# A change to a kernel

A Trainium2 kernel in Tile for eight cores. Each change is traced through the code before it is run; then its result is given, and at the end why.

## The inputs

From the reference program:

~~~python
kernel_name = 'mk_conv_attn_hybrid_d2_conv_nhwc128_90e233'
def setup_float32(seed: int = 0):
    np.random.seed(seed)
    _w = jnp.asarray
    def _rec_inputs():
        import jax
        import jax.numpy as jnp
        _gk = jax.random.key(0)
        x = -0.0005207 + 1.001 * jax.random.normal(jax.random.fold_in(_gk, 1), (4, 32, 128, 128), jnp.float32)
        return x
    x = _rec_inputs()
    def _L0_conv_setup():
        import jax, jax.numpy as jnp
        import numpy as np
        R = 2
        key = jax.random.key(0)
        k1, k2 = jax.random.split(key)
        x = jax.random.normal(k1, (4, 32, 128, 128), dtype=jnp.float32)
        gamma = jax.random.normal(k2, (1,), dtype=jnp.float32)
        return {'x': x, 'gamma': gamma}
    _L0_conv_all = _L0_conv_setup()
    _L0_conv_in = {k: v for k, v in _L0_conv_all.items() if k in ('gamma', )}
    del _L0_conv_all
    def _L1_attn_setup():
        import jax, jax.numpy as jnp
        import numpy as np
        B, N, D = (8, 8192, 128)
        H, KQ = (8, 64)
        key = jax.random.key(0)
        k1, k2, k3, k4 = jax.random.split(key, 4)
        std = 0.02
        x = jax.random.normal(k1, (B, N, D), dtype=jnp.float32)
        Wk = jax.random.normal(k2, (H, KQ, D), dtype=jnp.float32) * std
        Wq = jax.random.normal(k3, (H, KQ, D), dtype=jnp.float32) * std
        Wv = jax.random.normal(k4, (H, D, D), dtype=jnp.float32) * std
        return {'x': x, 'Wk': Wk, 'Wq': Wq, 'Wv': Wv}
    _L1_attn_all = _L1_attn_setup()
    _L1_attn_in = {k: v for k, v in _L1_attn_all.items() if k in ('Wk', 'Wq', 'Wv', )}
    del _L1_attn_all
    def _L1_ffn_setup():
        import jax, jax.numpy as jnp
        import numpy as np
        B, N, D, C, E, K = (8, 8192, 128, 128, 8, 2)
        key = jax.random.key(0)
        k0, k1, k2 = jax.random.split(key, 3)
        x = jax.random.normal(k0, (B, N, D), dtype=jnp.float32)
        router_w = jax.random.normal(k1, (D, E), dtype=jnp.float32) * 0.05
        router_b = jnp.zeros((E,), dtype=jnp.float32)
        expert_w = jax.random.normal(k2, (E, D, C), dtype=jnp.float32) * (1.0 / np.sqrt(D))
        expert_b = jnp.zeros((E, C), dtype=jnp.float32)
        return {'x': x, 'router_w': router_w, 'router_b': router_b, 'expert_w': expert_w, 'expert_b': expert_b}
    _L1_ffn_all = _L1_ffn_setup()
    _L1_ffn_in = {k: v for k, v in _L1_ffn_all.items() if k in ('router_w', 'router_b', 'expert_w', 'expert_b', )}
    del _L1_ffn_all
    return {
        "x": x,
        "L0_conv_gamma": _L0_conv_in["gamma"],
        "L1_attn_Wk": _L1_attn_in["Wk"],
        "L1_attn_Wq": _L1_attn_in["Wq"],
        "L1_attn_Wv": _L1_attn_in["Wv"],
        "L1_ffn_router_w": _L1_ffn_in["router_w"],
        "L1_ffn_router_b": _L1_ffn_in["router_b"],
        "L1_ffn_expert_w": _L1_ffn_in["expert_w"],
        "L1_ffn_expert_b": _L1_ffn_in["expert_b"],
    }
def setup_inputs():
    return {k: jnp.asarray(v).astype(jnp.bfloat16) for k, v in setup_float32(0).items()}
~~~

## The kernel

This version passes the check below.

~~~python
from concourse import mybir, bass
from concourse.masks import make_identity
from concourse.replica_groups import get_cc_xor_peer_info
ACT = mybir.ActivationFunctionType
ALU = mybir.AluOpType
AX = mybir.AxisListType
ET = mybir.EngineType
f32 = mybir.dt.float32
bf16 = mybir.dt.bfloat16
N_ARMS = 512
CHUNKS = [(0, 4), (4, 4), (8, 4), (12, 2), (14, 2)]
def input_shard_spec():
    return {"x": (("core_a", "core_b"), None, "hbm", None)}
def peer(arm, xor):
    return get_cc_xor_peer_info(arm.logical, xor, node_id_4=arm.node_id_4)
def kernel(tc, ins, outs):
    nc = tc.nc
    out = outs[0]
    x = ins["x"]
    with (
        tc.manual_schedule(engines={ET.PE, ET.Activation, ET.DVE, ET.SP, ET.Pool}),
        tc.sbuf_pool(name="sb", bufs=1) as sb,
        tc.sbuf_pool(name="wk", bufs=4) as wk,
    ):
        T = sb.tile([128, 16, 128], bf16, name="T")
        xs = x[0].rearrange("c (hb k) w -> hb c (k w)", hb=4)
        Tf = T[:].rearrange("p k w -> p (k w)")
        for j in range(4):
            (nc.sync, nc.scalar)[j % 2].dma_start(out=Tf[:, j * 512:j * 512 + 512], in_=xs[:, :, j * 512:j * 512 + 512])
        nc.scalar.preload_act_table_set("natural_log_exp_and_others")
        gam = sb.tile([128, 1], bf16, name="gam")
        wq = sb.tile([128, 4, 128], bf16, name="wq")
        wk_ = sb.tile([128, 4, 128], bf16, name="wk_")
        wv = sb.tile([128, 8, 128], bf16, name="wv")
        we = sb.tile([128, 8, 128], bf16, name="we")
        wr = sb.tile([128, 8], bf16, name="wr")
        rb = sb.tile([128, 8], bf16, name="rb")
        kb = sb.tile([32, 4, 128], bf16, name="kb")
        xres = sb.tile([128, 2, 8, 128], bf16, name="xres")
        ident = sb.tile([128, 128], bf16, name="ident")
        make_identity(nc, ident[:])
        nc.gpsimd.memset(kb[:], 0.0)
        qT = sb.tile([128, 16, 130], bf16, name="qT")
        qTp = sb.tile([128, 16, 130], bf16, name="qTp")
        qn = sb.tile([128, 16, 128], bf16, name="qn")
        qnp = sb.tile([128, 16, 128], bf16, name="qnp")
        nc.gpsimd.memset(qT[:, :, 128:130], 1.0)
        onesb = sb.tile([128, 1], bf16, name="onesb")
        nc.vector.memset(onesb[:], 1.0)
        mone = sb.tile([128, 1], f32, name="mone")
        nc.vector.memset(mone[:], -1.0)
        epsc = sb.tile([128, 1], f32, name="epsc")
        nc.vector.memset(epsc[:], 1e-5)
        cmat = sb.tile([128, 128], bf16, name="cmat")
        gamf = sb.tile([128, 1], f32, name="gamf")
        rbf = sb.tile([128, 8], f32, name="rbf")
        def late_loads():
            nc.sync.dma_start(out=gam[:], in_=ins["L0_conv_gamma"][:].unsqueeze(0).broadcast_to([128, 1]))
            nc.sync.dma_start(out=wq[:], in_=ins["L1_attn_Wq"][:].rearrange("(j a) k d -> (a k) j d", a=2))
            nc.sync.dma_start(out=wk_[:], in_=ins["L1_attn_Wk"][:].rearrange("(j a) k d -> (a k) j d", a=2))
            nc.sync.dma_start(out=wv[:], in_=ins["L1_attn_Wv"][:].rearrange("h e d -> e h d"))
            nc.sync.dma_start(out=we[:], in_=ins["L1_ffn_expert_w"][:].rearrange("e d c -> d e c"))
            nc.sync.dma_start(out=wr[:], in_=ins["L1_ffn_router_w"][:, :])
            nc.sync.dma_start(out=rb[:], in_=ins["L1_ffn_router_b"][:].unsqueeze(0).broadcast_to([128, 8]))
            for k in range(4):
                nc.sync.dma_start(out=kb[k * 8:(k + 1) * 8, k, :], in_=ins["L1_ffn_expert_b"][:, :])
            xr = x[0].rearrange("c (e f h r) w -> e f r c h w", e=2, f=2, r=2)
            for e in range(2):
                for f in range(2):
                    for r in range(2):
                        p0 = f * 64 + r * 32
                        nc.sync.dma_start(out=xres[p0:p0 + 32, e], in_=xr[e, f, r])
        Mpeer = sb.tile([128, 128], bf16, name="Mpeer")
        every = sb.tile([128, 8, 16, 128], bf16, name="every")
        Mb = sb.tile([128, 128], bf16, name="Mb")
        T1p = sb.tile([128, 8, 4, 256], bf16, name="T1p")
        mine = sb.tile([128, 16, 128], bf16, name="mine")
        x1 = sb.tile([128, 2, 8, 128], bf16, name="x1")
        x1s = sb.tile([128, 2, 8, 128], bf16, name="x1s")
        x1sT = sb.tile([128, 2048], bf16, name="x1sT")
        idv = ident[:].rearrange("p (f r c) -> p f r c", f=2, r=2)
        def tokcols(t, e, h):
            return t.rearrange("p (h r e f c) -> p h e f r c", h=2, r=2, e=2, f=2, c=32)[:, h, e]
        with tc.collective(
            replica_groups=[list(range(8))],
            shared_outs=[qnp[:], qTp[:], Mpeer[:], T1p[:], every[:]],
            sems=4 + len(CHUNKS),
        ) as cc:
            st = sb.tile([128, 6, 16], f32, name="st")
            mv = sb.tile([128, 16], f32, name="mv")
            dm = sb.tile([128, 16], f32, name="dm")
            rstd = sb.tile([128, 16], f32, name="rstd")
            def gv(t, A, h):
                if A == 0:
                    return t.rearrange("p (e a g) -> p a e g", e=2, a=2)[:, 0]
                return t.rearrange("p (e a q h) -> p a h e q", e=2, a=2, q=2)[:, 1, h]
            def slots(A, h, xp):
                r = []
                for q in range(2):
                    for e in range(2):
                        for g in ((0, 1) if A == 0 else (h,)):
                            src = None
                            if xp is not None:
                                src = xp[q][:, e, g, :] if A == 0 else xp[h, q][:, e, :]
                            r.append((e, 4 * A + 2 * q + g, src))
                return r
            def ln_stats(A, h, xp):
                for e, s, src in slots(A, h, xp):
                    nc.vector.bn_stats(st[:, :, e * 8 + s], src)
            def ln_agg(A, h):
                mvv, dmv = gv(mv[:], A, h), gv(dm[:], A, h)
                nc.vector.tensor_tensor(dmv, gv(st[:, 1], A, h), gv(st[:, 4], A, h), ALU.subtract)
                nc.vector.tensor_tensor(mvv, gv(st[:, 2], A, h), gv(st[:, 5], A, h), ALU.add)
                nc.vector.tensor_tensor(dmv, dmv, dmv, ALU.mult)
                nc.vector.scalar_tensor_tensor(mvv, dmv, 32.0, mvv, ALU.mult, ALU.add)
            def ln_rstd(A, h):
                mvv = gv(mv[:], A, h)
                nc.scalar.activation(mvv, mvv, ACT.Ln, scale=1.0 / 128, bias=epsc[:])
                nc.scalar.activation(gv(rstd[:], A, h), mvv, ACT.Exp, scale=-0.5)
            def ln_apply(A, h, xp, n_act):
                sl = slots(A, h, xp)
                for i, (e, s, src) in enumerate(sl):
                    if src is None:
                        src = x1[:, e, s, :]
                    r = rstd[:, e * 8 + s:e * 8 + s + 1]
                    if i < len(sl) - n_act:
                        nc.vector.tensor_scalar(x1s[:, e, s, :], src, r, None, ALU.mult)
                    else:
                        nc.scalar.activation(x1s[:, e, s, :], src, ACT.Copy, scale=r)
            def xt_pe(A, tp):
                for q in range(2):
                    for e in range(2):
                        for h in range(2):
                            nc.tensor.transpose(tokcols(tp[:, q * 512:(q + 1) * 512], e, h), x1s[:, e, 4 * A + 2 * q + h, :], ident[:])
            with (
                tc.sbuf_pool(name="sa", bufs=1) as sa,
                tc.sbuf_pool(name="sp", bufs=4) as sp,
                tc.psum_pool(name="pa", bufs=4) as pa,
            ):
                pS_ctx = tc.psum_pool(name="pS", bufs=2)
                pS = pS_ctx.__enter__()
                def bank(name, dt=f32):
                    return pa.tile([128, 512 if dt == f32 else 1024], dt, name=name, tag="a")
                Tv = T[:].rearrange("p (q h r) (w s) -> p q r s h w", q=4, h=2, r=2, s=2)
                d2 = sb.tile([128, 16], f32, name="d2")
                ri = sb.tile([128, 16], f32, name="ri")
                qs = sa.tile([128, 16, 128], bf16, name="qs")
                tps, tns = {}, {}
                def pos_pe(q):
                    tp = bank(f"tp{q}", bf16)
                    for rr in range(4):
                        for h in range(2):
                            nc.tensor.transpose(tp[h * 64:(h + 1) * 64, rr * 128:(rr + 1) * 128],
                                                Tv[:, q, rr % 2, rr // 2, h], ident[:])
                    tps[q] = tp
                def pos_evac(q):
                    nc.vector.tensor_copy(qT[:, q * 4:q * 4 + 4, 0:128].rearrange("p b (r c) -> p b r c", r=4),
                                          tps[q][:, 0:512].rearrange("p (r b c) -> p b r c", r=4, b=4))
                def pos_sq(q, act):
                    for b in range(4):
                        t = q * 4 + b
                        jk = sp.tile([128, 128], bf16, name=f"jk{t}", tag="jk")
                        if b % 2 == 0 or not act:
                            nc.vector.tensor_tensor_reduce(out=jk[:], in0=qT[:, t, 0:128], in1=qT[:, t, 0:128], op0=ALU.mult,
                                                           op1=ALU.add, scale=1.0, scalar=0.0, accum_out=d2[:, t:t + 1])
                        else:
                            nc.scalar.activation(jk[:], qT[:, t, 0:128], ACT.Square, accum_out=d2[:, t:t + 1])
                def pos_ri(q):
                    g = slice(q * 4, q * 4 + 4)
                    nc.scalar.activation(ri[:, g], d2[:, g], ACT.Ln)
                    nc.scalar.activation(ri[:, g], ri[:, g], ACT.Exp, scale=-0.5)
                def pos_scale(q, act):
                    for b in range(4):
                        t = q * 4 + b
                        if b % 2 == 0 or not act:
                            nc.vector.tensor_scalar(qs[:, t, :], qT[:, t, 0:128], ri[:, t:t + 1], None, ALU.mult)
                        else:
                            nc.scalar.activation(qs[:, t, :], qT[:, t, 0:128], ACT.Copy, scale=ri[:, t:t + 1])
                def pos_tn(q):
                    tn = bank(f"tn{q}", bf16)
                    for b in range(4):
                        nc.tensor.transpose(tn[:, b * 128:(b + 1) * 128], qs[:, q * 4 + b, :], ident[:])
                    tns[q] = tn
                def pos_out(q, act=False):
                    dst = qn[:, q * 4:q * 4 + 4, :].rearrange("p a b -> p (a b)")
                    if act:
                        nc.scalar.copy(dst, tns[q][:, 0:512])
                    else:
                        nc.vector.tensor_copy(dst, tns[q][:, 0:512])
                for q in range(4):
                    pos_pe(q)
                pos_evac(0)
                pos_sq(0, True)
                pos_evac(1)
                pos_ri(0)
                pos_sq(1, True)
                pos_scale(0, True)
                pos_tn(0)
                pos_ri(1)
                pos_scale(1, True)
                pos_out(0)
                pos_tn(1)
                pos_out(1)
                pos_evac(2)
                pos_evac(3)
                late_loads()
                own = [0, 1, 2, 3, 8, 4, 9, 5, 10, 6, 11, 7, 12, 13, 14, 15]
                halves = [[("o", t) for t in own] + [("p", t) for t in range(8, 16)] + [("p", t) for t in range(8)],
                          [("o", t) for t in range(8, 16)] + [("p", t) for t in range(8, 16)]]
                steps = [(A, k) for A in range(2) for k in halves[A]]
                Ss = {}
                qB = qn[:, 8:16, :].rearrange("p a (i x) -> p i a x", i=4)
                T1o = sa.tile([128, 8, 4, 256], bf16, name="T1o")
                T1x = sa.tile([128, 8, 4, 256], bf16, name="T1x")
                PBo = sa.tile([128, 8, 4, 256], bf16, name="PBo")
                PBp = sa.tile([128, 8, 4, 256], bf16, name="PBp")
                def score(i):
                    A, (src, t) = steps[i]
                    Sp = pS.tile([128, 1024], f32, name=f"S{i}", tag="S")
                    kt = qn[:, t, :] if src == "o" else qnp[:, t, :]
                    for j in range(2):
                        if A == 0:
                            rhs = qn[:, j * 4:j * 4 + 4, :].rearrange("p a b -> p (a b)")
                        else:
                            rhs = qB[:, 2 * j:2 * j + 2]
                        nc.tensor.matmul(Sp[:, j * 512:(j + 1) * 512], kt, rhs, start=True, stop=True)
                    Ss[i] = Sp
                def mirror(PT, src, a):
                    T1 = T1o if src == "o" else T1x
                    dst = T1[:].rearrange("p b j (a x) -> p a (b j) x", a=8)[:, a]
                    nc.vector.transpose(out=dst, in_=PT[:].rearrange("p (m y) -> p m y", y=32))
                def spread(T1, PB):
                    for i in range(4):
                        for j in range(4):
                            nc.sync.dma_start(out=PB[j * 32:(j + 1) * 32, :, i, :], in_=T1[i * 32:(i + 1) * 32, :, j, :])
                def exchange_p():
                    for arm in tc.SwitchCoreId([ET.Pool], n=N_ARMS):
                        p = peer(arm, 1)
                        cc.remote_dma(T1p[:], T1x[:], remote_sem=cc.sems[3], pid=p.peer_pid,
                                      routing_id=p.peer_routing_id, dma_engine_mask=p.peer_dma_mask)
                    cc.wait_inc(cc.sems[3], 16, acquire=[T1p[:]])
                    spread(T1p, PBp)
                def exchange():
                    for arm in tc.SwitchCoreId([ET.Pool], n=N_ARMS):
                        p = peer(arm, 1)
                        cc.remote_dma(qnp[:], qn[:], remote_sem=cc.sems[0], pid=p.peer_pid,
                                      routing_id=p.peer_routing_id, dma_engine_mask=p.peer_dma_mask)
                        cc.remote_dma(qTp[:], qT[:], remote_sem=cc.sems[1], pid=p.peer_pid,
                                      routing_id=p.peer_routing_id, dma_engine_mask=p.peer_dma_mask)
                    cc.wait_inc(cc.sems[0], 16, acquire=[qnp[:]])
                    cc.wait_inc(cc.sems[1], 16, acquire=[qTp[:]])
                Wd = {}
                def center(w, n):
                    s = sb.tile([128, n], f32, name=f"cs_{w.name}")
                    nc.vector.tensor_reduce(s[:], w[:], AX.X, ALU.add)
                    nc.vector.tensor_scalar(s[:], s[:], 1.0 / 128, None, ALU.mult)
                    o = sb.tile([128, n, 128], bf16, name=f"c_{w.name}")
                    nc.vector.tensor_tensor(o[:], w[:], s[:].unsqueeze(2).broadcast_to([128, n, 128]), ALU.subtract)
                    return o
                AT = sb.tile([128, 8, 128], bf16, name="AT")
                WvT = sb.tile([128, 1024], bf16, name="WvT")
                Wc = sb.tile([128, 1024], bf16, name="Wc")
                Rx = sb.tile([128, 9], bf16, name="Rx")
                def w_center():
                    nc.vector.tensor_scalar(cmat[:], ident[:], -1.0 / 128, None, ALU.add)
                    nc.vector.tensor_copy(gamf[:], gam[:])
                    nc.vector.tensor_copy(rbf[:], rb[:])
                    Wd["q"], Wd["k"], Wd["v"] = center(wq, 4), center(wk_, 4), center(wv, 8)
                def w_at(h2):
                    ps = bank(f"at{h2}")
                    for i in range(4):
                        pr = slice(64 * h2, 64 * h2 + 64)
                        nc.tensor.matmul(ps[:, i * 128:(i + 1) * 128], Wd["k"][pr, i, :], Wd["q"][pr, i, :], start=True, stop=True)
                    nc.vector.tensor_copy(AT[:, h2 * 4:h2 * 4 + 4, :].rearrange("p a b -> p (a b)"), ps[:])
                def w_vt():
                    ps = bank("wvt", bf16)
                    for h in range(8):
                        nc.tensor.transpose(ps[:, h * 128:(h + 1) * 128], Wd["v"][:, h, :], ident[:])
                    nc.vector.tensor_copy(WvT[:], ps[:])
                def w_c(j):
                    ps = bank(f"wc{j}")
                    nc.tensor.matmul(ps[:], cmat[:], we[:].rearrange("p e c -> p (e c)")[:, j * 512:(j + 1) * 512], start=True, stop=True)
                    nc.vector.tensor_copy(Wc[:, j * 512:(j + 1) * 512], ps[:])
                def w_r():
                    ps = bank("wr_")
                    nc.tensor.matmul(ps[:, 0:8], cmat[:], wr[:], start=True, stop=True)
                    nc.vector.tensor_copy(Rx[:, 0:8], ps[:, 0:8])
                    nc.vector.tensor_copy(Rx[:, 8:9], onesb[:])
                xqs = {}
                def post_scale(A, banks):
                    w = 3 - A
                    if A not in xqs:
                        xqs[A] = (sb.tile([128, 8, 128], bf16, name=f"xq{A}"), sb.tile([128, 8], f32, name=f"rc{A}"))
                    xq, rc = xqs[A]
                    av = [a[:, 0:390].rearrange("p (a b) -> p a b", b=130) for a in accs[A]]
                    us = [(j, slice(w * j, min(w * j + w, 8)), min(w, 8 - w * j)) for j in banks]
                    for j, u, n in us:
                        nc.vector.reciprocal(rc[:, u], av[j][:, 0:n, 128])
                    u = slice(us[0][1].start, us[-1][1].stop)
                    nc.vector.tensor_scalar(rc[:, u], rc[:, u], gamf[:], None, ALU.mult)
                    for j, u, n in us:
                        nc.vector.tensor_tensor(xq[:, u, :], av[j][:, 0:n, 0:128],
                                                rc[:, u].unsqueeze(2).broadcast_to([128, n, 128]), ALU.mult)
                def post_a(xp):
                    for q in range(2):
                        nc.tensor.matmul(xp[q], ident[:], xres[:, :, 2 * q:2 * q + 2, :], start=True, stop=False)
                    for q in range(2):
                        for hq in range(4):
                            f = hq % 2
                            for s_ in range(2):
                                o = xp[q][f * 64:f * 64 + 64, hq // 2].rearrange("p h (w s) -> p s (h w)", s=2)[:, s_]
                                nc.tensor.matmul(o, xqs[0][0][:, q * 4 + hq, s_ * 64:s_ * 64 + 64], ident[:],
                                                 start=False, stop=(hq >= 2 and s_ == 1))
                def post_b_res(xp, h):
                    for q in range(2):
                        nc.tensor.matmul(xp[h, q], ident[:], xres[:, :, 4 + 2 * q + h, :], start=(h == 1 or q == 0), stop=False)
                def post_b(xp, i):
                    h, v = i // 2, i % 2
                    idx = ident[:].rearrange("p (e f x) -> p f e x", e=2, f=2)
                    for q in range(2):
                        for f in range(2):
                            for s_ in range(2):
                                o = xp[h, q][f * 64:f * 64 + 64].rearrange("p e (v x s) -> p v s e x", v=2, s=2)[:, v, s_]
                                nc.tensor.matmul(o, xqs[1][0][:, 2 * i + q, s_ * 64:s_ * 64 + 64], idx[:, f],
                                                 start=False, stop=(v == 1 and s_ == 1 and (q == 1 or h == 1)))
                fill = {
                    0: [lambda: pos_sq(2, False), lambda: pos_ri(2)],
                    1: [lambda: pos_scale(2, False), lambda: pos_sq(3, False), lambda: pos_ri(3)],
                    2: [lambda: pos_tn(2), lambda: pos_out(2), lambda: pos_scale(3, False)],
                    4: [lambda: pos_tn(3), lambda: pos_out(3), exchange],
                    18: [lambda: spread(T1o, PBo)],
                    24: [exchange_p, w_center],
                    27: [lambda: w_c(0)], 28: [lambda: w_c(1), w_r], 29: [lambda: w_at(0)], 30: [lambda: w_at(1), w_vt],
                }
                accs = {}
                score(0)
                score(1)
                def av_mm(A, u, lhsT, V, first, last):
                    w = 3 - A
                    nc.tensor.matmul(accs[A][u // w][:, (u % w) * 130:(u % w) * 130 + 129], lhsT, V,
                                     start=(first and u % w == 0), stop=(last and (u % w == w - 1 or u == 7)))
                def vals(src, t):
                    return qT[:, t, 0:129] if src == "o" else qTp[:, t, 0:129]
                for i, (A, (src, t)) in enumerate(steps):
                    first = i in (0, 32)
                    if first:
                        accs[A] = [bank(f"av{A}_{j}") for j in range(3 + A)]
                    PT = sp.tile([128, 1024], bf16, name=f"PT{i}", tag="PT", bufs=6)
                    nc.scalar.activation(PT[:], Ss.pop(i)[:], ACT.Exp, bias=mone[:])
                    if A == 0 and t >= 8:
                        mirror(PT, src, t - 8)
                    for fn in fill.get(i, []):
                        fn()
                    if i + 2 < len(steps):
                        score(i + 2)
                    for u in range(8):
                        av_mm(A, u, PT[:, u * 128:(u + 1) * 128], vals(src, t), first, i == 31)
                    if i == 31:
                        post_scale(0, (0, 1, 2))
                def mirrored(i):
                    for src, PB in (("o", PBo), ("p", PBp)):
                        for t in range(8):
                            for v in range(2):
                                av_mm(1, 2 * i + v, PB[:, t, i, v * 128:(v + 1) * 128], vals(src, t), False, src == "p" and t == 7)
                pS_ctx.__exit__(None, None, None)
                with tc.psum_pool(name="pX", bufs=4) as pX:
                    def xbank(name):
                        return pX.tile([128, 512], f32, name=name, tag="x")
                    def v4(t):
                        return t[:].rearrange("p (e h w) -> p e h w", e=2, h=2)
                    xpA = [v4(xbank(f"xpA{q}")) for q in range(2)]
                    mirrored(0)
                    post_a(xpA)
                    for q in range(2):
                        nc.scalar.copy(x1[:, :, 2 * q:2 * q + 2, :], xpA[q])
                    post_scale(1, (0,))
                    ln_stats(0, 0, xpA)
                    ln_agg(0, 0)
                    ln_rstd(0, 0)
                    mirrored(1)
                    post_scale(1, (1,))
                    ln_apply(0, 0, None, 0)
                    b0 = v4(xbank("xpB0"))
                    xpB = {(0, q): b0[:, q] for q in range(2)}
                    post_b_res(xpB, 0)
                    post_b(xpB, 0)
                    for q in range(2):
                        xpB[1, q] = v4(xbank(f"xpB1{q}"))[:, 0]
                    G = xbank("G")
                    def gram(A, h):
                        sl = slots(A, h, None)
                        for n, (e, sg, _) in enumerate(sl):
                            t = x1s[:, e, sg, :]
                            nc.tensor.matmul(G[:, 0:128], t, t, start=(A == 0 and n == 0), stop=(A == 1 and h == 1 and n == 3))
                    def post_evac(h):
                        for q in range(2):
                            nc.scalar.copy(x1[:, :, 4 + 2 * q + h, :], xpB[h, q])
                    mirrored(2)
                    post_b(xpB, 1)
                    post_scale(1, (2,))
                    ln_stats(1, 0, xpB)
                    ln_agg(1, 0)
                    ln_rstd(1, 0)
                    ln_apply(1, 0, xpB, 4)
                    post_b_res(xpB, 1)
                    post_b(xpB, 2)
                    mirrored(3)
                    post_scale(1, (3,))
                    gram(0, 0)
                    gram(1, 0)
                    post_b(xpB, 3)
                    ln_stats(1, 1, xpB)
                    ln_agg(1, 1)
                    post_evac(0)
                    ln_rstd(1, 1)
                    ln_apply(1, 1, xpB, 2)
                    gram(1, 1)
                    Gb = sb.tile([128, 128], bf16, name="Gb")
                    nc.vector.tensor_copy(Gb[:], G[:, 0:128])
                    post_evac(1)
            with (
                tc.sbuf_pool(name="sq", bufs=1) as sq,
                tc.psum_pool(name="pk", bufs=2) as pk,
                tc.psum_pool(name="py", bufs=4) as py,
                tc.psum_pool(name="po", bufs=2) as po,
            ):
                def small(name, dt=f32):
                    return pk.tile([128, 512 if dt == f32 else 1024], dt, name=name, tag="k")
                def ybank(name):
                    return py.tile([128, 512], f32, name=name, tag="y")
                Ub = sq.tile([128, 1024], bf16, name="Ub")
                xtA = small("xtA", bf16)
                xt_pe(0, xtA)
                for j in range(2):
                    ps = ybank(f"U{j}")
                    nc.tensor.matmul(ps[:], Gb[:], WvT[:, j * 512:(j + 1) * 512], start=True, stop=True)
                    if j == 0:
                        nc.vector.tensor_copy(Ub[:, 0:512], ps[:])
                    else:
                        nc.scalar.copy(Ub[:, 512:1024], ps[:])
                xtB = small("xtB", bf16)
                xt_pe(1, xtB)
                for q in range(2):
                    nc.scalar.copy(x1sT[:, q * 512:(q + 1) * 512], xtA[:, q * 512:(q + 1) * 512])
                Mp = small("Mp")
                for h in range(8):
                    nc.tensor.matmul(Mp[:, 0:128], AT[:, (h % 2) * 4 + h // 2, :], Ub[:, h * 128:(h + 1) * 128], start=(h == 0), stop=(h == 7))
                nc.vector.tensor_copy(Mb[:], Mp[:, 0:128])
                for arm in tc.SwitchCoreId([ET.Pool], n=N_ARMS):
                    p = peer(arm, 1)
                    cc.remote_dma(Mpeer[:], Mb[:], remote_sem=cc.sems[2], pid=p.peer_pid,
                                  routing_id=p.peer_routing_id, dma_engine_mask=p.peer_dma_mask)
                cc.wait_inc(cc.sems[2], 16, acquire=[Mpeer[:]])
                nc.vector.tensor_copy(x1sT[:, 1024:1536], xtB[:, 0:512])
                nc.vector.tensor_copy(x1sT[:, 1536:2048], xtB[:, 512:1024])
                t2T = sq.tile([128, 16, 128], bf16, name="t2T")
                sqT = sq.tile([128, 16, 128], bf16, name="sqT")
                tps = []
                for j in range(4):
                    A, q = j // 2, j % 2
                    tp = ybank(f"t2p{j}")
                    tps.append(tp)
                    n = 0
                    for e in range(2):
                        for h in range(2):
                            nc.tensor.matmul(tokcols(tp[:], e, h), x1[:, e, 4 * A + 2 * q + h, :], idv, start=(n == 0), stop=False)
                            n += 1
                for j in range(4):
                    nc.tensor.matmul(tps[j][:], Mb[:], x1sT[:, j * 512:(j + 1) * 512], start=False, stop=False)
                RP = small("RP")
                RPv = RP[:, 0:160].rearrange("p (k s) -> p k s", s=10)
                for j in range(4):
                    nc.tensor.matmul(tps[j][:], Mpeer[:], x1sT[:, j * 512:(j + 1) * 512], start=False, stop=True)
                for j in range(4):
                    d = t2T[:, j * 4:j * 4 + 4, :].rearrange("p a b -> p (a b)")
                    dq = sqT[:, j * 4:j * 4 + 4, :].rearrange("p a b -> p (a b)")
                    if j % 2 == 0:
                        nc.vector.tensor_copy(d, tps[j][:])
                        nc.vector.tensor_tensor(dq, d, d, ALU.mult)
                    else:
                        nc.scalar.copy(d, tps[j][:])
                        nc.scalar.activation(dq, tps[j][:], ACT.Square)
                m2 = sb.tile([128, 16], f32, name="m2")
                r2 = sb.tile([128, 16], f32, name="r2")
                top = sb.tile([128, 16], f32, name="top")
                rr2 = sb.tile([128, 16], f32, name="rr2")
                lg = sb.tile([128, 16, 8], f32, name="lg")
                ex = sb.tile([128, 16, 8], f32, name="ex")
                l2 = sb.tile([128, 16, 8], f32, name="l2")
                ww = sb.tile([128, 16, 8], f32, name="ww")
                wb = sb.tile([128, 16, 8], bf16, name="wb")
                def router_mm(H):
                    for k in range(8 * H, 8 * H + 8):
                        nc.tensor.matmul(RPv[:, k, 0:9], t2T[:, k, :], Rx[:], start=True, stop=True)
                        nc.tensor.matmul(RPv[:, k, 9:10], sqT[:, k, :], onesb[:], start=True, stop=True)
                def router(H):
                    ks = slice(8 * H, 8 * H + 8)
                    R, m, r, tp_, q_ = RPv[:, ks, :], m2[:, ks], r2[:, ks], top[:, ks], rr2[:, ks]
                    l, e, z, w = lg[:, ks, :], ex[:, ks, :], l2[:, ks, :], ww[:, ks, :]
                    def b8(t):
                        return t.unsqueeze(2).broadcast_to([128, 8, 8])
                    tt = nc.vector.tensor_tensor
                    yield lambda: nc.scalar.activation(m, R[:, :, 8], ACT.Square, scale=128.0 ** -0.5)
                    yield lambda: tt(m, R[:, :, 9], m, ALU.subtract)
                    yield lambda: nc.vector.tensor_scalar(m, m, 0.0, None, ALU.max)
                    def rs():
                        nc.scalar.activation(m, m, ACT.Ln, scale=1.0 / 128, bias=epsc[:])
                        nc.scalar.activation(r, m, ACT.Exp, scale=-0.5)
                    yield rs
                    yield lambda: tt(l, R[:, :, 0:8], b8(r), ALU.mult)
                    yield lambda: tt(l, l, rbf[:].unsqueeze(1).broadcast_to([128, 8, 8]), ALU.add)
                    yield lambda: nc.vector.tensor_reduce(tp_, l, AX.X, ALU.max)
                    yield lambda: tt(z, l, b8(tp_), ALU.is_ge)
                    def ex_():
                        tt(e, l, b8(tp_), ALU.subtract)
                        nc.scalar.activation(e, e, ACT.Exp)
                    yield lambda: nc.vector.scalar_tensor_tensor(z, z, -3e38, l, ALU.mult, ALU.add)
                    yield ex_
                    yield lambda: nc.vector.tensor_reduce(q_, z, AX.X, ALU.max)
                    yield lambda: tt(z, l, b8(q_), ALU.is_ge)
                    yield lambda: tt(e, e, z, ALU.mult)
                    yield lambda: nc.vector.tensor_reduce(tp_, e, AX.X, ALU.add)
                    yield lambda: tt(z, e, b8(r), ALU.mult)
                    yield lambda: nc.vector.reciprocal(tp_, tp_)
                    yield lambda: tt(w, z, b8(tp_), ALU.mult)
                def router_b():
                    nc.vector.tensor_tensor(wb[:], ex[:], top[:].unsqueeze(2).broadcast_to([128, 16, 8]), ALU.mult)
                wT = sb.tile([32, 4, 128], bf16, name="wT")
                def bias_prep():
                    wt_ps = small("wtp", bf16)
                    for j in range(4):
                        nc.tensor.transpose(wt_ps[0:32, j * 128:(j + 1) * 128], wb[:, j * 4:j * 4 + 4, :].rearrange("p a b -> p (a b)"), ident[:])
                    nc.vector.tensor_copy(wT[:].rearrange("p a b -> p (a b)"), wt_ps[0:32, 0:512])
                Ys, prs, ops = {}, {}, {}
                def ymm(k):
                    Ys[k] = []
                    for j in range(2):
                        y = ybank(f"y{k}_{j}")
                        nc.tensor.matmul(y[:], t2T[:, k, :], Wc[:, j * 512:(j + 1) * 512], start=True, stop=True)
                        Ys[k].append(y)
                NEV = 3
                ysb = sq.tile([128, NEV, 1024], bf16, name="ysb")
                def yevac(k, j):
                    nc.scalar.copy(ysb[:, k, j * 512:(j + 1) * 512], Ys[k][j][:])
                def prod(k):
                    pr = wk.tile([128, 1024], bf16, name=f"pr{k}", tag="pr")
                    y0, y1 = Ys.pop(k)
                    prs[k] = pr
                    def io(e):
                        c = slice(e * 128, (e + 1) * 128)
                        if k < NEV:
                            src = ysb[:, k, c]
                        else:
                            src = (y0, y1)[e // 4][:, (e % 4) * 128:(e % 4 + 1) * 128]
                        return pr[:, c], src, ww[:, k, e:e + 1]
                    if k < NEV:
                        for e in range(8):
                            d, s, w = io(e)
                            if e < 4:
                                nc.vector.tensor_scalar(d, s, w, None, ALU.mult)
                            elif e < 6:
                                nc.scalar.activation(d, s, ACT.Copy, scale=w)
                            else:
                                nc.gpsimd.tensor_scalar(d, s, w, None, ALU.mult)
                        return
                    nc.vector.tensor_tensor(
                        pr[:, 0:512].rearrange("p (e c) -> p e c", e=4), y0[:].rearrange("p (e c) -> p e c", e=4),
                        ww[:, k, 0:4].unsqueeze(2).broadcast_to([128, 4, 128]), ALU.mult)
                    for e in range(5, 8):
                        d, s, w = io(e)
                        nc.scalar.activation(d, s, ACT.Copy, scale=w)
                    _, s, w = io(4)
                    nc.vector.scalar_tensor_tensor(pr[:, 0:128], s, w, pr[:, 0:128], ALU.mult, ALU.add)
                def red(k, op, j, last):
                    o = op[:, j * 128:(j + 1) * 128]
                    nc.tensor.matmul(o, t2T[:, k, :], ident[:], start=(k == 0), stop=False)
                    for e in range(8):
                        if e != 4 or k < NEV:
                            nc.tensor.matmul(o, ident[:], prs[k][:, e * 128:(e + 1) * 128], start=False, stop=(last and e == 7))
                router_mm(0)
                ymm(0)
                router_mm(1)
                ymm(1)
                g0, g1 = list(router(0)), list(router(1))
                lag = 3
                ev = {7: (0, 0), 8: (0, 1), 11: (1, 0), 13: (1, 1), 14: (2, 0), 15: (2, 1)}
                for i in range(len(g0) + lag):
                    if i < len(g0):
                        g0[i]()
                    if i >= lag:
                        g1[i - lag]()
                    if i in ev:
                        yevac(*ev[i])
                        if ev[i][1] == 1:
                            ymm(ev[i][0] + 2)
                prod(0)
                router_b()
                bias_prep()
                def store(eng, k0, kn, ranks):
                    for r in ranks:
                        src = mine if r == 0 else every[:, r]
                        dst = out[r // 2].rearrange("c (s b k) w -> s b c (k w)", s=2, b=4)[r % 2]
                        eng.dma_start(out=dst[:, :, k0 * 128:(k0 + kn) * 128],
                                      in_=src[:, k0:k0 + kn, :].rearrange("p a b -> p (a b)"))
                def stores(engine, eng, k0, kn, ranks):
                    for arm in tc.SwitchCoreId([engine], n=N_ARMS):
                        if arm.logical % 8 == 0:
                            store(eng, k0, kn, ranks)
                for ci, (k0, kn) in enumerate(CHUNKS):
                    op = po.tile([128, 512], f32, name=f"op{ci}", tag="o")
                    def bias():
                        nc.tensor.matmul(op[:, 0:kn * 128], wT[:, k0 // 4, :], kb[:, k0 % 4:k0 % 4 + kn, :].rearrange("p a b -> p (a b)"),
                                         start=(ci > 0), stop=(ci == 0))
                    if ci > 0:
                        bias()
                    for k in range(k0, k0 + kn):
                        if k + 1 < 16:
                            prod(k + 1)
                        red(k, op, k - k0, ci > 0 and k == k0 + kn - 1)
                        if 5 <= k + 3 < 16:
                            ymm(k + 3)
                    if ci == 0:
                        bias()
                    nc.scalar.copy(mine[:, k0:k0 + kn, :].rearrange("p a b -> p (a b)"), op[:, 0:kn * 128])
                    for arm in tc.SwitchCoreId([ET.Pool], n=N_ARMS):
                        r = arm.logical % 8
                        if r:
                            p = peer(arm, r)
                            cc.remote_dma(every[:, r, k0:k0 + kn, :], mine[:, k0:k0 + kn, :], remote_sem=cc.sems[4 + ci],
                                          pid=p.peer_pid, routing_id=p.peer_routing_id, dma_engine_mask=p.peer_dma_mask)
                        else:
                            cnt = 0
                            for q in range(1, 8):
                                cnt += bin(get_cc_xor_peer_info(arm.logical ^ q, q, node_id_4=arm.node_id_4).peer_dma_mask).count("1")
                            cc.wait_inc(cc.sems[4 + ci], cnt, acquire=[every[:, :, k0:k0 + kn, :]])
                    stores(ET.SP, nc.sync, k0, kn, range(5))
                    stores(ET.Pool, nc.gpsimd, k0, kn, range(5, 8))
~~~

## The check

Each version is built for the chip and then run in the instruction-level simulator with its race detector on. The run must end, and the outputs must be finite and agree with the reference within bounds. A version can fail by a data race, a semaphore race, a deadlock, NaN or inf, wrong values, a read of memory that it has not written, or a refusal by the build. The simulator fills memory that was never written with NaN and refuses most reads of bytes that still belong to an earlier tile. Tile gives a tile its slot at its first write; tiles of one tag take their slots in the order in which the code first writes them, while other ready work may be reordered; a deadlock over slots is found when the kernel is built. The race detector takes semaphore waits and drains, with what follows from them, as order. Queue order serves between TensorE's matmuls and transposes, except in the row-tile case below; on another engine it does not order a compute instruction's write after an earlier compute instruction's read, whatever the distance. It also counts as data races, when nothing orders them, two engines on one PSUM bank and 32-partition quadrant, reads included; two matmuls from different row tiles of one tiling mode into one bank and quadrant; and two Pool instructions in which different Q7 cores both read or both write the same 16 partitions, the cores being counted from each operand's start partition. A wait on an engine's compute instruction covers its earlier compute instructions. Most reads of SBUF or PSUM bytes last written under another tensor's name are refused, padding included.

## Change 1, to the kernel above

~~~diff
--- before.py
+++ after.py
@@ -106,6 +106,8 @@
                 return r
             def ln_stats(A, h, xp):
                 for e, s, src in slots(A, h, xp):
+                    if src is None:
+                        src = x1[:, e, s, :]
                     nc.vector.bn_stats(st[:, :, e * 8 + s], src)
             def ln_agg(A, h):
                 mvv, dmv = gv(mv[:], A, h), gv(dm[:], A, h)
@@ -263,8 +265,6 @@
                 Rx = sb.tile([128, 9], bf16, name="Rx")
                 def w_center():
                     nc.vector.tensor_scalar(cmat[:], ident[:], -1.0 / 128, None, ALU.add)
-                    nc.vector.tensor_copy(gamf[:], gam[:])
-                    nc.vector.tensor_copy(rbf[:], rb[:])
                     Wd["q"], Wd["k"], Wd["v"] = center(wq, 4), center(wk_, 4), center(wv, 8)
                 def w_at(h2):
                     ps = bank(f"at{h2}")
@@ -288,7 +288,7 @@
                     nc.vector.tensor_copy(Rx[:, 8:9], onesb[:])
                 xqs = {}
                 def post_scale(A, banks):
-                    w = 3 - A
+                    w = 3
                     if A not in xqs:
                         xqs[A] = (sb.tile([128, 8, 128], bf16, name=f"xq{A}"), sb.tile([128, 8], f32, name=f"rc{A}"))
                     xq, rc = xqs[A]
@@ -301,16 +301,17 @@
                     for j, u, n in us:
                         nc.vector.tensor_tensor(xq[:, u, :], av[j][:, 0:n, 0:128],
                                                 rc[:, u].unsqueeze(2).broadcast_to([128, n, 128]), ALU.mult)
-                def post_a(xp):
-                    for q in range(2):
-                        nc.tensor.matmul(xp[q], ident[:], xres[:, :, 2 * q:2 * q + 2, :], start=True, stop=False)
-                    for q in range(2):
-                        for hq in range(4):
-                            f = hq % 2
-                            for s_ in range(2):
-                                o = xp[q][f * 64:f * 64 + 64, hq // 2].rearrange("p h (w s) -> p s (h w)", s=2)[:, s_]
-                                nc.tensor.matmul(o, xqs[0][0][:, q * 4 + hq, s_ * 64:s_ * 64 + 64], ident[:],
-                                                 start=False, stop=(hq >= 2 and s_ == 1))
+                def post_a(q):
+                    t = bank(f"xpA{q}")
+                    xp = t[:].rearrange("p (e h w) -> p e h w", e=2, h=2)
+                    nc.tensor.matmul(xp, ident[:], xres[:, :, 2 * q:2 * q + 2, :], start=True, stop=False)
+                    for hq in range(4):
+                        f = hq % 2
+                        for s_ in range(2):
+                            o = xp[f * 64:f * 64 + 64, hq // 2].rearrange("p h (w s) -> p s (h w)", s=2)[:, s_]
+                            nc.tensor.matmul(o, xqs[0][0][:, q * 4 + hq, s_ * 64:s_ * 64 + 64], ident[:],
+                                             start=False, stop=(hq >= 2 and s_ == 1))
+                    nc.vector.tensor_copy(x1[:, :, 2 * q:2 * q + 2, :], xp)
                 def post_b_res(xp, h):
                     for q in range(2):
                         nc.tensor.matmul(xp[h, q], ident[:], xres[:, :, 4 + 2 * q + h, :], start=(h == 1 or q == 0), stop=False)
@@ -329,14 +330,19 @@
                     2: [lambda: pos_tn(2), lambda: pos_out(2), lambda: pos_scale(3, False)],
                     4: [lambda: pos_tn(3), lambda: pos_out(3), exchange],
                     18: [lambda: spread(T1o, PBo)],
-                    24: [exchange_p, w_center],
-                    27: [lambda: w_c(0)], 28: [lambda: w_c(1), w_r], 29: [lambda: w_at(0)], 30: [lambda: w_at(1), w_vt],
+                    24: [exchange_p, lambda: nc.vector.tensor_copy(gamf[:], gam[:]), lambda: nc.vector.tensor_copy(rbf[:], rb[:])],
+                    33: [w_center],
+                    35: [lambda: w_c(0)], 36: [lambda: w_c(1)], 37: [w_r], 38: [lambda: w_at(0)], 39: [lambda: w_at(1)], 40: [w_vt],
+                    41: [lambda: post_a(0)],
+                    42: [lambda: post_a(1)],
+                    43: [lambda: ln_stats(0, 0, None), lambda: ln_agg(0, 0)],
+                    46: [lambda: ln_rstd(0, 0), lambda: ln_apply(0, 0, None, 0)],
                 }
                 accs = {}
                 score(0)
                 score(1)
                 def av_mm(A, u, lhsT, V, first, last):
-                    w = 3 - A
+                    w = 3
                     nc.tensor.matmul(accs[A][u // w][:, (u % w) * 130:(u % w) * 130 + 129], lhsT, V,
                                      start=(first and u % w == 0), stop=(last and (u % w == w - 1 or u == 7)))
                 def vals(src, t):
@@ -344,7 +350,7 @@
                 for i, (A, (src, t)) in enumerate(steps):
                     first = i in (0, 32)
                     if first:
-                        accs[A] = [bank(f"av{A}_{j}") for j in range(3 + A)]
+                        accs[A] = [bank(f"av{A}_{j}") for j in range(3)]
                     PT = sp.tile([128, 1024], bf16, name=f"PT{i}", tag="PT", bufs=6)
                     nc.scalar.activation(PT[:], Ss.pop(i)[:], ACT.Exp, bias=mone[:])
                     if A == 0 and t >= 8:
@@ -357,33 +363,19 @@
                         av_mm(A, u, PT[:, u * 128:(u + 1) * 128], vals(src, t), first, i == 31)
                     if i == 31:
                         post_scale(0, (0, 1, 2))
-                def mirrored(i):
+                def mirrored(us):
                     for src, PB in (("o", PBo), ("p", PBp)):
                         for t in range(8):
-                            for v in range(2):
-                                av_mm(1, 2 * i + v, PB[:, t, i, v * 128:(v + 1) * 128], vals(src, t), False, src == "p" and t == 7)
+                            for u in us:
+                                av_mm(1, u, PB[:, t, u // 2, (u % 2) * 128:(u % 2 + 1) * 128], vals(src, t), False, src == "p" and t == 7)
                 pS_ctx.__exit__(None, None, None)
                 with tc.psum_pool(name="pX", bufs=4) as pX:
                     def xbank(name):
                         return pX.tile([128, 512], f32, name=name, tag="x")
                     def v4(t):
                         return t[:].rearrange("p (e h w) -> p e h w", e=2, h=2)
-                    xpA = [v4(xbank(f"xpA{q}")) for q in range(2)]
-                    mirrored(0)
-                    post_a(xpA)
-                    for q in range(2):
-                        nc.scalar.copy(x1[:, :, 2 * q:2 * q + 2, :], xpA[q])
-                    post_scale(1, (0,))
-                    ln_stats(0, 0, xpA)
-                    ln_agg(0, 0)
-                    ln_rstd(0, 0)
-                    mirrored(1)
-                    post_scale(1, (1,))
-                    ln_apply(0, 0, None, 0)
                     b0 = v4(xbank("xpB0"))
                     xpB = {(0, q): b0[:, q] for q in range(2)}
-                    post_b_res(xpB, 0)
-                    post_b(xpB, 0)
                     for q in range(2):
                         xpB[1, q] = v4(xbank(f"xpB1{q}"))[:, 0]
                     G = xbank("G")
@@ -395,18 +387,23 @@
                     def post_evac(h):
                         for q in range(2):
                             nc.scalar.copy(x1[:, :, 4 + 2 * q + h, :], xpB[h, q])
-                    mirrored(2)
+                    mirrored((0, 1, 2))
+                    post_scale(1, (0,))
+                    mirrored((3, 4, 5))
+                    post_b_res(xpB, 0)
+                    post_b_res(xpB, 1)
+                    post_b(xpB, 0)
+                    post_scale(1, (1,))
+                    gram(0, 0)
+                    mirrored((6,))
                     post_b(xpB, 1)
-                    post_scale(1, (2,))
+                    post_b(xpB, 2)
                     ln_stats(1, 0, xpB)
                     ln_agg(1, 0)
                     ln_rstd(1, 0)
                     ln_apply(1, 0, xpB, 4)
-                    post_b_res(xpB, 1)
-                    post_b(xpB, 2)
-                    mirrored(3)
-                    post_scale(1, (3,))
-                    gram(0, 0)
+                    mirrored((7,))
+                    post_scale(1, (2,))
                     gram(1, 0)
                     post_b(xpB, 3)
                     ln_stats(1, 1, xpB)
~~~

### Trace

1. The hunks, in order.
 - `ln_stats`: with `src is None` it reads `x1[:, e, s, :]` (bf16, SBUF).
 - `w_center`: loses the `gamf` and `rbf` copies.
 - `post_scale`: `w = 3` for both A, so u maps to banks differently for A=1.
 - `post_a(q)`: takes one q, allocates `bank(f"xpA{q}")` from pool `pa`, tag "a", and evacuates with `nc.vector.tensor_copy` into `x1`.
 - `fill`: step 24 gets the `gamf`/`rbf` copies. Weight work moves to 33 and 35–40, `post_a` to 41/42, the A=0 statistics to 43, rstd and apply to 46.
 - `av_mm`: `w = 3`.
 - `accs[A]`: three banks.
 - `mirrored(us)`: takes a tuple of u.
 - `pX`: the `xpA` block is removed, leaving `xpB0`, `xpB10`, `xpB11`, `G`.
 - Tail: reordered.

2. Slots of tag "a" (4 banks). `tp0..3` come first, then `tn0` and `tn1`, all read by DVE copies. At i=0 `av0_0..2` take three; `tn2` (i=2) and `tn3` (i=4) use the fourth in turn. At i=31 `post_scale(0, (0, 1, 2))` is the last reader of `av0_*`. At i=32 `av1_0..2` take three.
 Does anything then starve? `wc0` (35), `wc1` (36), `wr_` (37), `at0` (38), `at1` (39), `wvt` (40), `xpA0` (41) and `xpA1` (42) each need one slot. Each has its evacuating DVE copy in the same fill function, so the next tile waits only on an earlier DVE instruction. Those copies wait on PE instructions issued before them. No cycle forms, and the av1 banks are never requested a fourth time.

3. New bank map for A=1. `u // 3`, `u % 3`: u=0,1,2 go to `av1_0` columns 0, 130, 260; u=3,4,5 to `av1_1`; u=6,7 to `av1_2` columns 0 and 130. The last column used is 260+129=389, below 512.
 At i=32 `first` is true, so `start` is set for u=0, 3, 6 only. The Trainium skill's PSUM page states that first_mm clears the bits of the whole bank in the written quadrants, and that later matmuls without it overwrite clear columns. u=1 and u=2 therefore overwrite and do not add to stale av0 data. From i=33 all accumulate.
 In `mirrored`, `last` falls at src "p", t=7; `stop` is set for u=2, u=5 and u==7. u=6 never carries stop, but u=7 closes its bank, just as u=2 closes `av1_0`. Consistent.

4. `post_scale(1, ...)`. Bank 0: slice 0:3, n=3; bank 1: slice 3:6, n=3; bank 2: slice(6, min(9, 8)), n=min(3, 2)=2. `range(3)` gives three views, and indices 0, 1, 2 exist. Reads cover columns 0:128 and 128 of each block, all written by the 129-wide outputs.

5. `mirrored(us)` indices. Old: `PB[:, t, i, v * 128:...]` with u=2i+v. New: `u // 2`, `u % 2`. For u=5: i=2, v=1, the same bytes. The tuples (0,1,2), (3,4,5), (6,), (7,) cover all eight once.

6. Does `post_b` read `xq1` before it is scaled? `post_b(xpB, i)` reads u = 2i+q.
 - i=0 needs u=0,1: after `post_scale(1, (0,))`.
 - i=1 needs u=2,3: after banks 0 and 1.
 - i=2 needs u=4,5: after bank 1.
 - i=3 needs u=6,7: after `mirrored((7,))` and `post_scale(1, (2,))`.
 All producers precede in program order, so Tile sees the dependences.

7. Does DVE read a bank that PE is still filling? `post_scale(1, (0,))` reads `av1_0` while PE goes on to u=3,4,5 in `av1_1`. `post_scale(1, (1,))` reads `av1_1` while PE works in `b0`, `G` and `av1_2`. `av1_2` is read only after u=7. Each tile has its own bank, so no pair shares one unsynchronised.

8. `xpB` banks. `post_b_res(xpB, 0)`: q=0 starts `b0`, q=1 does not and finds clear bits on its own columns. `post_b_res(xpB, 1)` now comes earlier but starts the separate banks `xpB10` and `xpB11`. `post_b(xpB, 2)` (h=1) before `ln_stats(1, 0, xpB)` touches those two, not `b0`. `b0` is complete after `post_b(xpB, 1)`: v=1, s_=1, q=1 has stop. Four tiles against `bufs=4`: no rotation at all. `pX` takes over the four banks of `pS` (2 × 1024 f32) after the last Exp reads.

9. `post_a` operands. The output `xp` is [128,2,2,128] f32, 512 columns, exactly one bank; rhs `xres[:, :, 2q:2q+2, :]` has the same shape. `xqs[0]` exists from i=31, ten steps earlier. `gamf` is written at i=24 before its use at i=31, and `gam` is loaded by `late_loads`. The copy of [128,2,2,128] from PSUM to bf16 SBUF on DVE is legal. `post_a(0)` and `post_a(1)` write x1 slots 0:2 and 2:4 for both e.

10. `ln_stats(0, 0, None)` at 43: `slots` gives s=2q+g in 0..3 and e in 0..1, eight reads, all written in step 9. The bn_stats input changes from f32 PSUM to bf16 SBUF, and VectorE converts to fp32 internally. The statistics now describe the rounded values that `ln_apply` also scales, a bf16-rounding difference only. `st` columns e*8+s are as before. `ln_agg` reads through `gv(..., 0, h)`, t = e*8 + 0..3: matching. At 46, `len(steps)` is 48, so the fill runs; `ln_rstd` writes rstd before apply. `slots(1, h, xpB)` always supplies a src, so the new branch is not taken there.

11. Moved weight work. `cmat` is written at 33, read at 35–37. `Wd` is filled at 33, read at 38–40. `AT`, `WvT`, `Wc` and `Rx` are read only after the loop. `w_at(0)` uses rows 0–63 and `w_at(1)` rows 64–127, possibly in the same physical bank. Different row tiles there would collide, but `at1`'s first write waits for the release of `at0`, after its DVE copy, which itself waits for the PE writes.

12. `gram(0, 0)`: starts `G` with n==0, reads eight x1s tiles written by `ln_apply` at 46. `gram(1, 0)` follows `ln_apply(1, 0, ...)`, and `gram(1, 1)` stops. `x1` slots 4..7 still come from `post_evac`, before the t2 matmuls.

13. Semaphores and remote DMAs are untouched; `exchange_p` stays at 24. No SBUF tile is added.

14. Weighing: the riskiest new access is the tag "a" rotation with three accumulators live. It is closed by the evacuating DVE copy inside each filler and by `range(3)`. The bf16 `bn_stats` input leaves a small doubt. A pass is expected.

Verdict before the run: it passes the check (chance of passing: 90 in 100).

### Result

The version passed the check.

## Why change 1 passed

A near version read memory that it had not written, or went out of bounds:

~~~text
concourse.bass_interp.WorkerFailure: Worker process crashed during simulation: 1 (exit code 1), 2 (exit code 1), 3 (exit code 1), 4 (exit code 1), 5 (exit code 1), 6 (exit code 1), 7 (exit code 1), 8 (exit code 1)
Worker 1 raised RuntimeError: Attempt to read data for sbuf tensor gamf_135 (id: 25) accessed memory that's uninitialized
(The other workers' errors are in this exception's `raised`, and on stderr.)
~~~

From that version to this one:

~~~diff
--- before.py
+++ after.py
@@ -266,6 +266,4 @@
                 def w_center():
                     nc.vector.tensor_scalar(cmat[:], ident[:], -1.0 / 128, None, ALU.add)
-                    nc.vector.tensor_copy(gamf[:], gam[:])
-                    nc.vector.tensor_copy(rbf[:], rb[:])
                     Wd["q"], Wd["k"], Wd["v"] = center(wq, 4), center(wk_, 4), center(wv, 8)
                 def w_at(h2):
@@ -333,5 +331,5 @@
                     4: [lambda: pos_tn(3), lambda: pos_out(3), exchange],
                     18: [lambda: spread(T1o, PBo)],
-                    24: [exchange_p],
+                    24: [exchange_p, lambda: nc.vector.tensor_copy(gamf[:], gam[:]), lambda: nc.vector.tensor_copy(rbf[:], rb[:])],
                     33: [w_center],
                     35: [lambda: w_c(0)], 36: [lambda: w_c(1)], 37: [w_r], 38: [lambda: w_at(0)], 39: [lambda: w_at(1)], 40: [w_vt],
~~~

The easiest place to break is `gamf`. `post_scale(0, (0, 1, 2))` runs at `i == 31` and reads it in `nc.vector.tensor_scalar(rc[:, u], rc[:, u], gamf[:], None, ALU.mult)`. In the kernel before the change, `w_center` held `nc.vector.tensor_copy(gamf[:], gam[:])` and ran at fill 24. The change moves `w_center` to 33, two steps after that read.

The near version kept the copy inside `w_center` at 33. Its message names `gamf_135` and says uninitialized memory was accessed. Tile orders a read after the writes traced before it, and here no write came first. The rule comes from the message and the stated check: memory must be written before it is read. The message does not print the reading instruction, but the code reads `gamf` only in the `post_scale` multiply, and the call at step 31 is the only one before the write at 33.

The passing version takes the copy out of `w_center` and puts `lambda: nc.vector.tensor_copy(gamf[:], gam[:])` in the list of fill 24, seven steps ahead of the read. `late_loads` loads `gam` before the loop. The `rbf` copy moves too, but its first reader is the router, after the loop, so 33 would have served it.

The rest of `w_center` may stay at 33: `cmat` and `Wd` are first read at 35 to 40.

On a chip. No chip run of this version is shown, and a pass in the simulator leaves that open.

The trace in hindsight. The forecast was right. Step 9 decided it: "`gamf` is written at i=24 before its use at i=31" is the line the near version lacked. Step 14 ranks the tag "a" rotation as riskiest instead; that place holds, yet the near version's run shows the `gamf` order was a real break point.

Step 3 is false in "The last column used is 260+129=389": the slice starts at 260 and has 129 columns, so the last one is 388, and 389 is its exclusive end. The bound below 512 still holds.

The pass settles step 14's doubt: the bf16 `bn_stats` input stays within the check's bounds. It also bears out the slot rotation of step 2.

To carry over. When a helper that fills several buffers is moved later in a fill schedule, check each buffer's first reader separately: here `gamf` is read at step 31, while `cmat`, `Wd` and `rbf` are first read after step 33.
